# A change to a kernel

A Trainium2 kernel in raw Bass. Each change is traced through the code before it is run; then its result is given, and at the end why.

## The inputs

The reference program's inputs, by name, type and shape:

~~~text
x: float32 [32, 128, 512]
cond_1024: float32 [32, 512]
L0_cond_Wx: float32 [512, 2048]
L0_cond_Wh: float32 [512, 2048]
L0_cond_b: float32 [2048]
L1_cond_W_z: float32 [512, 512]
L1_cond_U_z: float32 [512, 512]
L1_cond_C_z: float32 [512, 512]
L1_cond_b_z: float32 [512]
L1_cond_W_r: float32 [512, 512]
L1_cond_U_r: float32 [512, 512]
L1_cond_C_r: float32 [512, 512]
L1_cond_b_r: float32 [512]
L1_cond_W: float32 [512, 512]
L1_cond_U: float32 [512, 512]
L1_cond_C: float32 [512, 512]
L1_cond_b: float32 [512]
~~~

## The kernel

This version passes the check below. Parts that the changes do not touch are left out, as marked.

~~~python
import concourse.bass as bass
from concourse import mybir
from contextlib import ExitStack
def lstm_then_gru(nc, x, cond, wx, wh, b0, w_z, u_z, c_z, b_z, w_r, u_r, c_r, b_r, w_h, u_h, c_h, b_h, out):
    f32 = mybir.dt.float32
    f16 = mybir.dt.float16
    bf16 = mybir.dt.bfloat16
    i32 = mybir.dt.int32
    ALU = mybir.AluOpType
    ACT = mybir.ActivationFunctionType
    AX = mybir.AxisListType
    RMAX = bass.bass_isa.ReduceOp.max
    B, T, D = x.shape
    P = 128
    K = D // P
    J = P // B
    G0 = wx.shape[1] // D
    G1 = 3
    GROUP = 4
    U = 2 * GROUP
    LAG = 2 * GROUP
    XA = 2 * GROUP
    SLAB = G0 * D
    XQ = B * T * D // P // SLAB
    HI, LO = 0, 1
    PASSES = [(HI, HI), (HI, LO), (LO, HI)]
    G_BEFORE = 8
    NS = 6
    assert T % U == 0 and J == K and GROUP * B == P
    EXPONENT = 0x7F800000
    TOP = 14
    LEAST = 2.0 ** -16
    def inverse_bits(n):
        return float((2 * 127 + n) << 23)
    def natural(a, t):
        return a[:, bass.ds(t, 1), :].rearrange("b t (j c) -> j b (t c)", j=J)
    with ExitStack() as ctx:
        def sbuf(name, shape, dt=f32):
            return ctx.enter_context(nc.sbuf_tensor(name, shape, dt))
        def psum(name, shape, dt=f32):
            return ctx.enter_context(nc.psum_tensor(name, shape, dt))
        def sem(name):
            return ctx.enter_context(nc.semaphore(name))
# ... lines 44 to 47 left out
        stage = sbuf("stage", [P, NS * SLAB])
        HALF = G1 * K * D
        ident = sbuf("ident", [P, P])
        term0 = sbuf("term0", [P, G0, D])
# ... lines 52 to 56 left out
        col = {name: sc[:, n:n + 1] for n, name in enumerate(names)}
        x_turn = sbuf("x_turn", [P, GROUP, P])
        x_nat = sbuf("x_nat", [P, GROUP, P])
        x2T = sbuf("x2T", [P, 2, 2, K, GROUP, B], f16)
        made0 = sbuf("made0", [P, G0, D])
        pre0 = sbuf("pre0", [P, GROUP, G0 * P])
        h2T = sbuf("h2T", [P, 2, P], f16)
        gates = sbuf("gates", [P, G0 * P])
# ... lines 65 to 70 left out
        h_nat = sbuf("h_nat", [P, 2, P])
        y_nat = sbuf("y_nat", [P, U, P])
        y2T = sbuf("y2T", [P, 2, 2, K, GROUP, B], f16)
        bias1 = y_nat[:, U - G1:U, :].rearrange("p s c -> p (s c)")
        def after(half, at, shape, dt=f32):
            n = 1
            for x_ in shape:
                n *= x_
            cols = n if dt == f32 else n // 2
            ap = stage[:, HALF * half + at:HALF * half + at + cols]
            if dt != f32:
                ap = ap.bitcast(dt)
            return (ap.rearrange("p (a b) -> p a b", a=shape[0]) if len(shape) == 2 else ap), at + cols
        made1, at = after(1, 0, [G1, D])
        pre1, at = after(1, at, [GROUP, G1 * P])
        term1, at = after(1, at, [G1, D])
        g2T, at = after(0, 0, [2, P], f16)
        rg2T, at = after(0, at, [2, P], f16)
        zr, at = after(0, at, [2 * P])
        rg, at = after(0, at, [P])
        keep, at = after(0, at, [P])
        cand1, at = after(0, at, [P])
        zc = rg
        g_nat = sbuf("g_nat", [P, 2, P])
        o_nat = sbuf("o_nat", [P, 2, P])
        h0T = o_nat[:, 0, :]
        ps_gates, ps_gru = (psum(f"ps_{a}", [P, 4 * P]) for a in ("gates", "gru"))
        ps_made0, ps_made1 = (psum(f"ps_{a}", [P, D]) for a in ("made0", "made1"))
        ps_x, ps_h, ps_y, ps_g = (psum(f"ps_{a}", [P, 4 * P]) for a in "xhyg")
# ... lines 100 to 108 left out
        x_turn_in = [sem(f"x_turn_in{n}") for n in range(GROUP)]
        x_in = [sem(f"x_in{n}") for n in range(GROUP)]
        term1_in = sem("term1_in")
        pre0_in = [sem(f"pre0_in{n}") for n in range(GROUP)]
        pre1_in = [sem(f"pre1_in{n}") for n in range(GROUP)]
# ... lines 114 to 134 left out
        w1_split = sem("w1_split")
        u1_hi = sem("u1_hi")
        u1_split = sem("u1_split")
        bias1_sum = sem("bias1_sum")
        h0T_sb = sem("h0T_sb")
        cond_ps = sem("cond_ps")
        xT_ps = sem("xT_ps")
        xT_hi = sem("xT_hi")
        xT_sb = sem("xT_sb")
        gates_ps = sem("gates_ps")
# ... lines 145 to 152 left out
        h_done = sem("h_done")
        hT_ps = sem("hT_ps")
        hT_hi = sem("hT_hi")
        hT_lo = sem("hT_lo")
# ... lines 157 to 160 left out
        made0_ps = sem("made0_ps")
        made0_sb = sem("made0_sb")
# ... lines 163 to 171 left out
        cand1_sum = sem("cand1_sum")
        cand1_done = sem("cand1_done")
        zc_done = sem("zc_done")
        g_done = sem("g_done")
        gT_ps = sem("gT_ps")
        gT_hi = sem("gT_hi")
        gT_lo = sem("gT_lo")
        o_done = sem("o_done")
        made1_ps = sem("made1_ps")
        made1_sb = sem("made1_sb")
        block = ctx.enter_context(nc.Block())
        def ticks(eng, tick):
            for n in range(U):
                tick(n, n, 0, True, False, n)
            with eng.Fori(1, T // U - 1) as i:
                for n in range(U):
                    tick(U * i + n, n, i, True, True, None)
            for t in range(T - U, T + LAG):
                tick(t, t % U, t // U, t < T, True, t)
        def slab(q):
            return stage[:, SLAB * (q % NS):SLAB * (q % NS) + SLAB]
        def staged(half, g):
            return stage[:, HALF * half + K * D * g:HALF * half + K * D * (g + 1)].rearrange("p (k n) -> p k n", k=K)
        def to_natural(eng, pre, made, q, gates, done):
            for j in range(J):
                eng.dma_start(pre[B * j:B * j + B, q, :].rearrange("b (g c) -> b g c", g=gates),
                              made[B * q:B * q + B, :, P * j:P * j + P]).then_inc(done, 16)
        @block.sync
        def _(sp):
            sp.dma_start(h_nat[:, 1, :], cond.rearrange("b (j c) -> j b c", j=J)).then_inc(h0_in, 16)
            for k in range(K):
                sp.dma_start(slab(k), wx[P * k:P * k + P, :]).then_inc(wx_in[k], 16)
            for q in range(GROUP):
                sp.dma_start(x_turn[:, q, :], natural(x, q)).then_inc(x_turn_in[q], 16)
                sp.dma_start(x_nat[:, q, :], natural(x, q)).then_inc(x_in[q], 16)
            for k in range(K):
# ... lines 208 to 225 left out
            def turn_load(m, slot):
                sp.dma_start(x_turn[:, slot, :], natural(x, m)).then_inc(x_turn_in[slot], 16)
            for m in range(GROUP, XA):
                sp.wait_ge(xT_ps, m - GROUP + 1)
                turn_load(m, m % GROUP)
            sp.wait_ge(made0_sb, G0)
            for q in range(GROUP):
                to_natural(sp, pre0, made0, q, G0, pre0_in[q])
            def tick(t, n, i, has_lstm, has_gru, static):
                s, q = t - LAG, n % GROUP
                if has_lstm and (static is None or static + XA < T):
                    sp.wait_ge(xT_ps, t + XA - GROUP + 1)
                    turn_load(t + XA, q)
                if static == 1:
                    sp.wait_ge(cond_ps, 1)
                    for g, u in enumerate((u_z, u_r, u_h)):
                        sp.dma_start(staged(0, g), u.rearrange("(k p) n -> p k n", p=P)).then_inc(u1_in[g], 16)
                if static == 3:
                    sp.wait_ge(w1_split, G1)
                    sp.wait_ge(bias1_sum, 1)
                    for r in range(GROUP):
                        for j in range(J):
                            sp.dma_start(term1[B * r:B * r + B, :, P * j:P * j + P],
                                         bias1[B * j:B * j + B, :].rearrange("b (g c) -> b g c", g=G1)
                                         ).then_inc(term1_in, 16)
                if q == GROUP - 1 and (static is None or static + 1 < T):
                    sp.wait_ge(made0_sb, G0 + t + 1)
                    for r in range(GROUP):
                        to_natural(sp, pre0, made0, r, G0, pre0_in[r])
                if static is None or GROUP <= static < T + GROUP:
                    if q == GROUP - 1:
                        sp.wait_ge(made1_sb, G1 * (2 * i + n // GROUP))
                        for r in range(GROUP - 1):
                            to_natural(sp, pre1, made1, r, G1, pre1_in[r])
                        if has_gru:
                            sp.wait_ge(cand1_sum, s + 1)
                        to_natural(sp, pre1, made1, q, G1, pre1_in[q])
                if has_gru:
                    sp.wait_ge(o_done, s + 3)
                    sp.dma_start(natural(out, s), o_nat[:, n % 2, :]).then_inc(out_done[n % 2], 16)
                if has_lstm and (static is None or static + GROUP < T):
                    sp.wait_ge(y_done, t + 1)
                    sp.dma_start(x_nat[:, q, :], natural(x, t + GROUP)).then_inc(x_in[q], 16)
# ... lines 269 to 272 left out
        def _(pool):
            for n in range(2):
                pool.sem_inc(out_done[n], 16)
            pool.sem_inc(o_done, 2)
            nc.gpsimd.memset(ident[:], 0.0).then_inc(zeroed, 1)
            pool.wait_ge(zeroed, 1)
            nc.gpsimd.affine_select(out=ident[:], in_=ident[:], compare_op=ALU.not_equal, fill=1.0, base=0,
                                    pattern=[[-1, P]], channel_multiplier=1).then_inc(consts, 1)
            def all_partitions(count, c0, c1):
                pool.wait_ge(raw_done, count)
                nc.gpsimd.partition_all_reduce(top[:, c0:c1], raw[:, c0:c1], P, RMAX).then_inc(top_done, 1)
            all_partitions(1, 0, 1)
            all_partitions(2, 1, 2)
            all_partitions(3, 2, 4)
            def tick(t, n, i, has_lstm, has_gru, static):
                q = n % GROUP
                if static == 3:
                    all_partitions(4, 4, 5)
                if static == 6:
                    all_partitions(5, 5, 6)
                if has_gru:
                    s = t - LAG
                    pool.wait_ge(g_done, s + 2)
                    pool.wait_ge(y_done, s + 1)
                    pool.wait_ge(out_done[n % 2], 16 * (U // 2 * (i - 1) + n // 2 + 1))
                    nc.gpsimd.tensor_tensor(o_nat[:, n % 2, :], y_nat[:, n, :], g_nat[:, n % 2, :], ALU.add
                                            ).then_inc(o_done, 1)
                if has_lstm:
                    pool.wait_ge(h_done, t + 1)
                    if has_gru:
                        pool.wait_ge(o_done, s + 3)
                        pool.wait_ge(yT_ps, s + 1)
                    if static is not None and static == U - G1:
                        pool.wait_ge(term1_in, 16 * GROUP * J)
                    pool.wait_ge(x_in[q], 16 * (2 * i + n // GROUP + 1))
                    nc.gpsimd.tensor_tensor(y_nat[:, n, :], x_nat[:, q, :], h_nat[:, n % 2, :], ALU.add
                                            ).then_inc(y_done, 1)
            ticks(pool, tick)
        @block.scalar
        def _(act):
# ... lines 313 to 321 left out
            for k in range(K):
                act.wait_ge(wx_in[k], 16)
                nc.scalar.activation(wx2[:, LO, k, :], slab(k), ACT.Abs, accum_out=sums[:, k:k + 1]
                                     ).then_inc(wx_abs, 1)
            for k in range(K):
                act.wait_ge(wh_in[k], 16)
                nc.scalar.activation(wh2[:, LO, k, :], slab(K + k), ACT.Abs, accum_out=sums[:, K + k:K + k + 1]
                                     ).then_inc(wh_abs, 1)
            for q in range(XQ):
                act.wait_ge(xs_in[q], 16)
                nc.scalar.activation(slab(2 * K + q), slab(2 * K + q), ACT.Abs,
                                     accum_out=sums[:, 2 * K + q:2 * K + q + 1]).then_inc(x_abs, 1)
            def by_k(ps):
                return ps[:, 0:P].rearrange("p (k b) -> p k b", k=K)
            act.wait_ge(scales0, 1)
            act.wait_ge(hT_ps, 1)
            nc.scalar.mul(h2T[:, HI, :], ps_h[:, 0:P], col["a_h"]).then_inc(hT_hi, 1)
            for m in range(XA):
                act.wait_ge(xT_ps, m + 1)
                nc.scalar.mul(x2T[:, m // GROUP, HI, :, m % GROUP, :], by_k((ps_x, ps_y)[m % 2]), col["a_x"]
                              ).then_inc(xT_hi, 1)
            def prepare(t):
                for t_abs, half, w2, arrived, summed, scaled, a, his, c in (
                        (2, 1, w12, w1_in, w1_abs, scale_w, "a_w", w1_hi, 2 * K + XQ),
                        (5, 0, u12, u1_in, u1_abs, scale_u, "a_u", u1_hi, 2 * K + XQ + G1)):
                    if t == t_abs:
                        for g in range(G1):
                            act.wait_ge(arrived[g], 16)
                            nc.scalar.activation(w2[:, LO, :, g, :], staged(half, g), ACT.Abs,
                                                 accum_out=sums[:, c + g:c + g + 1]).then_inc(summed, 1)
                    if t == t_abs + 1:
                        act.wait_ge(scaled, 1)
                        for g in range(G1):
                            nc.scalar.mul(w2[:, HI, :, g, :], staged(half, g), col[a]).then_inc(his, 1)
            def tick(t, n, i, has_lstm, has_gru, static):
                s, q, parity = t - LAG, n % GROUP, n // GROUP
                if static is not None:
                    prepare(static)
                if has_lstm:
                    act.wait_ge(cand0_sum, t + 1)
                    nc.scalar.activation(cand0[:], gates[:, 3 * P:4 * P], ACT.Tanh).then_inc(cand0_done, 1)
                    act.wait_ge(ifo_sum, t + 1)
                    nc.scalar.activation(ifo, ifo, ACT.Sigmoid).then_inc(ifo_done, 1)
                if has_gru:
                    act.wait_ge(zr_sum, s + 1)
                    nc.scalar.activation(zr, zr, ACT.Sigmoid).then_inc(zr_done, 1)
                if has_lstm:
                    act.wait_ge(cell_done, t + 1)
                    nc.scalar.activation(tanh_c[:], cell[:], ACT.Tanh).then_inc(tanh_c_done, 1)
                if static is None or 1 <= static <= T:
                    act.wait_ge(yT_ps, t)
                    nc.scalar.mul(y2T[:, (n - 1) % U // GROUP, HI, :, (n - 1) % GROUP, :], by_k(ps_y), col["a_y"]
                                  ).then_inc(yT_hi, 1)
                if has_gru:
                    act.wait_ge(cand1_sum, s + 1)
                    nc.scalar.activation(cand1, cand1, ACT.Tanh).then_inc(cand1_done, 1)
                if has_lstm and static != T - 1:
                    act.wait_ge(hT_ps, t + 2)
                    nc.scalar.mul(h2T[:, HI, :], ps_h[:, 0:P], col["a_h"]).then_inc(hT_hi, 1)
                if has_gru and static != T + LAG - 1:
                    act.wait_ge(gT_ps, s + 1)
                    nc.scalar.mul(g2T[:, HI, :], ps_g[:, 0:P], col["a_g"]).then_inc(gT_hi, 1)
                if has_lstm and (static is None or static + XA < T):
                    act.wait_ge(xT_ps, t + XA + 1)
                    nc.scalar.mul(x2T[:, parity, HI, :, q, :], by_k(ps_x), col["a_x"]).then_inc(xT_hi, 1)
            ticks(act, tick)
        @block.vector
        def _(dve):
            nc.vector.memset(cell[:], 0.0).then_inc(states_zeroed, 1)
            nc.vector.memset(g_nat[:, 1, :], 0.0).then_inc(g_done, 1)
            nc.vector.memset(col["dummy"], 0.0).then_inc(states_zeroed, 1)
            nc.vector.memset(col["a_g"], 2.0 ** TOP).then_inc(states_zeroed, 1)
            links = [0]
            def link(instruction):
                links[0] += 1
                instruction.then_inc(link_done, 1)
                dve.wait_ge(link_done, links[0])
            def factor(name, bound, n=TOP):
                link(nc.vector.tensor_scalar(col["work"], bound, LEAST, None, ALU.max))
                link(nc.vector.tensor_scalar(col["work"].bitcast(i32), col["work"].bitcast(i32), EXPONENT, None,
                                             ALU.bitwise_and))
                link(nc.vector.tensor_scalar(col[name].bitcast(i32), col["work"].bitcast(i32), -1.0, inverse_bits(n),
                                             ALU.mult, ALU.add))
            def undo(name, a, b, done=None):
                link(nc.vector.tensor_tensor(col["work"], col[a], col[b], ALU.mult))
                last = nc.vector.tensor_scalar(col[name].bitcast(i32), col["work"].bitcast(i32), -1.0, inverse_bits(0),
                                               ALU.mult, ALU.add)
                if done is None:
                    link(last)
                else:
                    last.then_inc(done, 1)
            def hi_part(hi, value, scale):
                return nc.vector.tensor_scalar(hi, value, scale, None, ALU.mult)
            def lo_part(lo, value, scale, hi):
                return nc.vector.scalar_tensor_tensor(lo, value, scale, hi, ALU.mult, ALU.subtract)
            def take_out(made, ps, term, r, done):
                nc.vector.scalar_tensor_tensor(made, ps[:], col[r], term, ALU.mult, ALU.add).then_inc(done, 1)
            def by_k(ps):
                return ps[:, 0:P].rearrange("p (k b) -> p k b", k=K)
            dve.wait_ge(h0_in, 16)
            link(nc.vector.tensor_reduce(raw[:, 3:4], h_nat[:, 1, :], AX.X, ALU.max, apply_absolute_value=True))
            dve.wait_ge(hT_ps, 1)
            nc.vector.tensor_copy(h0T, ps_h[:, 0:P]).then_inc(h0T_sb, 1)
            for n, (w2, summed, his, split, name) in enumerate(((wx2, wx_abs, wx_hi, wx_split, "a_wx"),
                                                                (wh2, wh_abs, wh_hi, wh_split, "a_wh"))):
# ... lines 427 to 430 left out
                for k in range(K):
                    hi_part(w2[:, HI, k, :], slab(K * n + k), col[name]).then_inc(his, 1)
                    dve.wait_ge(his, k + 1)
                    lo_part(w2[:, LO, k, :], slab(K * n + k), col[name], w2[:, HI, k, :]).then_inc(split, 1)
            dve.wait_ge(x_abs, XQ)
            nc.vector.tensor_reduce(raw[:, 2:3], sums[:, 2 * K:2 * K + XQ], AX.X, ALU.max).then_inc(raw_done, 1)
# ... lines 437 to 443 left out
            undo("r_h", "a_h", "a_wh", scales0)
            dve.wait_ge(hT_hi, 1)
            lo_part(h2T[:, LO, :], ps_h[:, 0:P], col["a_h"], h2T[:, HI, :]).then_inc(hT_lo, 1)
            for m in range(XA):
                if m == GROUP:
                    dve.wait_ge(bias0_in, 16)
                    for g in range(G0):
                        dve.wait_ge(made0_ps, g + 1)
                        take_out(made0[:, g, :], (ps_made0, ps_made1)[g % 2], term0[:, g, :], "r_x", made0_sb)
                dve.wait_ge(xT_hi, m + 1)
                lo_part(x2T[:, m // GROUP, LO, :, m % GROUP, :], by_k((ps_x, ps_y)[m % 2]), col["a_x"],
                        x2T[:, m // GROUP, HI, :, m % GROUP, :]).then_inc(xT_sb, 1)
            def prepare(t):
                if t == 2:
                    dve.wait_ge(cond_ps, 1)
                    dve.wait_ge(bias1_in, 16 * G1 * J)
                    nc.vector.tensor_tensor(bias1, ps_gru[:, 0:G1 * P], bias1, ALU.add).then_inc(bias1_sum, 1)
                for t_split, c, half, w2, summed, scaled, a, r, other, his, split in (
                        (3, 4, 1, w12, w1_abs, scale_w, "a_w", "r_y", "a_y", w1_hi, w1_split),
                        (6, 5, 0, u12, u1_abs, scale_u, "a_u", "r_g", "a_g", u1_hi, u1_split)):
                    if t == t_split:
                        dve.wait_ge(summed, G1)
                        c0 = 2 * K + XQ + G1 * (c - 4)
                        nc.vector.tensor_reduce(raw[:, c:c + 1], sums[:, c0:c0 + G1], AX.X, ALU.max
                                                ).then_inc(raw_done, 1)
                        dve.wait_ge(top_done, c)
                        factor(a, top[:, c:c + 1])
                        undo(r, other, a, scaled)
                        for g in range(G1):
                            dve.wait_ge(his, g + 1)
                            lo_part(w2[:, LO, :, g, :], staged(half, g), col[a], w2[:, HI, :, g, :]
                                    ).then_inc(split, 1)
                if t == 6:
                    dve.wait_ge(u1_split, G1)
                    nc.vector.memset(g2T[:, HI, :], 0.0).then_inc(gT_hi, 1)
                    nc.vector.memset(g2T[:, LO, :], 0.0).then_inc(gT_lo, 1)
            def tick(t, n, i, has_lstm, has_gru, static):
                s, q, parity = t - LAG, n % GROUP, n // GROUP
                group = 2 * i + parity
                old_g, new_g = g_nat[:, (n + 1) % 2, :], g_nat[:, n % 2, :]
                if static is not None:
                    prepare(static)
                if has_lstm:
                    dve.wait_ge(gates_ps, t + 1)
                    dve.wait_ge(pre0_in[q], 16 * J * (group + 1))
                    nc.vector.scalar_tensor_tensor(gates[:, 3 * P:4 * P], ps_gates[:, 3 * P:4 * P], col["r_h"],
                                                   pre0[:, q, 3 * P:4 * P], ALU.mult, ALU.add).then_inc(cand0_sum, 1)
                    nc.vector.scalar_tensor_tensor(ifo, ps_gates[:, 0:3 * P], col["r_h"],
                                                   pre0[:, q, 0:3 * P], ALU.mult, ALU.add).then_inc(ifo_sum, 1)
                    dve.wait_ge(ifo_done, t + 1)
                    nc.vector.tensor_tensor(ig[:], ifo[:, 0:P], cand0[:], ALU.mult).then_inc(ig_done, 1)
# ... lines 495 to 499 left out
                    nc.vector.tensor_tensor(cell[:], ig[:], fc[:], ALU.add).then_inc(cell_done, 1)
                if has_gru:
                    dve.wait_ge(gru_ps, s + 1)
                    dve.wait_ge(pre1_in[q], 16 * J * (group - LAG // GROUP + 1))
                    dve.wait_ge(g_done, s + 1)
                    nc.vector.scalar_tensor_tensor(zr, ps_gru[:, 0:2 * P], col["r_g"], pre1[:, q, 0:2 * P],
                                                   ALU.mult, ALU.add).then_inc(zr_sum, 1)
                if has_lstm:
# ... lines 508 to 510 left out
                    nc.vector.tensor_tensor(h_nat[:, n % 2, :], ifo[:, 2 * P:3 * P], tanh_c[:], ALU.mult
                                            ).then_inc(h_done, 1)
                if has_gru:
                    dve.wait_ge(zr_done, s + 1)
# ... lines 515 to 517 left out
                    dve.wait_ge(rgT_ps, s + 1)
                    hi_part(rg2T[:, HI, :], ps_g[:, 0:P], col["a_g"]).then_inc(rgT_hi, 1)
                    dve.wait_ge(rgT_hi, s + 1)
                    lo_part(rg2T[:, LO, :], ps_g[:, 0:P], col["a_g"], rg2T[:, HI, :]).then_inc(rgT_lo, 1)
                if static is None or 1 <= static <= T:
                    m = (n - 1) % U
                    dve.wait_ge(yT_hi, t)
                    lo_part(y2T[:, m // GROUP, LO, :, m % GROUP, :], by_k(ps_y), col["a_y"],
                            y2T[:, m // GROUP, HI, :, m % GROUP, :]).then_inc(yT_sb, 1)
                if has_lstm and (static is None or static + GROUP < T):
                    dve.wait_ge(made0_ps, G0 + t + 1)
                    for r in range(GROUP):
                        dve.wait_ge(pre0_in[r], 16 * J * (group + 1))
                    take_out(made0[:, q, :], ps_made0, term0[:, q, :], "r_x", made0_sb)
                if has_gru:
                    dve.wait_ge(hh_ps, s + 1)
                    nc.vector.scalar_tensor_tensor(cand1, ps_gru[:, 2 * P:3 * P], col["r_g"],
                                                   pre1[:, q, 2 * P:3 * P], ALU.mult, ALU.add).then_inc(cand1_sum, 1)
                    dve.wait_ge(cand1_done, s + 1)
                    nc.vector.tensor_tensor(zc, zr[:, 0:P], cand1, ALU.mult).then_inc(zc_done, 1)
                    dve.wait_ge(zc_done, s + 1)
                    dve.wait_ge(keep_done, s + 1)
                    dve.wait_ge(o_done, s + 1)
                    nc.vector.tensor_tensor(new_g, zc, keep, ALU.subtract).then_inc(g_done, 1)
                if has_lstm and static != T - 1:
                    dve.wait_ge(hT_hi, t + 2)
                    lo_part(h2T[:, LO, :], ps_h[:, 0:P], col["a_h"], h2T[:, HI, :]).then_inc(hT_lo, 1)
                if has_gru and static != T + LAG - 1:
                    dve.wait_ge(gT_hi, s + 2)
                    lo_part(g2T[:, LO, :], ps_g[:, 0:P], col["a_g"], g2T[:, HI, :]).then_inc(gT_lo, 1)
                if has_lstm and (static is None or static + XA < T):
                    dve.wait_ge(xT_hi, t + XA + 1)
                    lo_part(x2T[:, parity, LO, :, q, :], by_k(ps_x), col["a_x"], x2T[:, parity, HI, :, q, :]
                            ).then_inc(xT_sb, 1)
                if q < G1 and (static is None or GROUP <= static < T + GROUP):
                    dve.wait_ge(made1_ps, G1 * (group - 1) + q + 1)
                    if static == GROUP:
                        dve.wait_ge(term1_in, 16 * GROUP * J)
                    if has_gru:
                        for r in range(GROUP):
                            dve.wait_ge(pre1_in[r], 16 * J * (group - 1))
                    take_out(made1[:, q, :], ps_made1, term1[:, q, :], "r_y", made1_sb)
            ticks(dve, tick)
        @block.tensor
        def _(pe):
            steps = [(a, b, k) for a, b in PASSES for k in range(K)]
            def recurrent(bank, lhsT, w, his, los, count):
                pe.wait_ge(his, count)
                for a, b, k in steps:
                    if a == LO and k == 0:
                        pe.wait_ge(los, count)
                    for j in range(J):
                        mm = nc.tensor.matmul(bank[B * j:B * j + B, :].rearrange("p (g c) -> p g c", c=P),
                                              lhsT[:, a, B * k:B * k + B], w(b, k, j),
                                              start=(a, b, k) == steps[0], stop=(a, b, k) == steps[-1])
                return mm
            def lstm_weights(b, k, j):
                return wh2[:, b, k, :].rearrange("p (g j c) -> p j g c", g=G0, j=J)[:, j]
            def gru_weights(g0, g1):
                return lambda b, k, j: u12[:, b, k, g0:g1, P * j:P * j + P]
            def lstm_input(bank, parity, g, first, last):
                for a, b, k in steps[first:last]:
                    mm = nc.tensor.matmul(bank[:], x2T[:, parity, a, k].rearrange("p t b -> p (t b)"),
                                          wx2[:, b, k, D * g:D * g + D],
                                          start=(a, b, k) == steps[0], stop=(a, b, k) == steps[-1])
                return mm
            def gru_input(parity, g, first, last):
                for a, b, k in steps[first:last]:
                    mm = nc.tensor.matmul(ps_made1[:], y2T[:, parity, a, k].rearrange("p t b -> p (t b)"),
                                          w12[:, b, k, g, :],
                                          start=(a, b, k) == steps[0], stop=(a, b, k) == steps[-1])
                return mm
            pe.wait_ge(consts, 1)
            pe.wait_ge(h0_in, 16)
            nc.tensor.transpose(ps_h[:, 0:P], h_nat[:, 1, :], ident[:]).then_inc(hT_ps, 1)
            for m in range(XA):
                if m == GROUP:
                    pe.wait_ge(wx_split, K)
                    for g in range(G0):
                        if g >= 2:
                            pe.wait_ge(made0_sb, g - 1)
                        pe.wait_ge(xT_sb, GROUP)
                        lstm_input((ps_made0, ps_made1)[g % 2], 0, g, 0, len(steps)).then_inc(made0_ps, 1)
                pe.wait_ge(x_turn_in[m % GROUP], 16 * (m // GROUP + 1))
                if m >= 2:
                    pe.wait_ge(xT_sb, m - 1)
                nc.tensor.transpose((ps_x, ps_y)[m % 2][:, 0:P], x_turn[:, m % GROUP, :], ident[:]).then_inc(xT_ps, 1)
            def tick(t, n, i, has_lstm, has_gru, static):
                s, q, parity = t - LAG, n % GROUP, n // GROUP
                if has_lstm:
                    if static == 0:
                        pe.wait_ge(wh_split, K)
                    recurrent(ps_gates, h2T, lstm_weights, hT_hi, hT_lo, t + 1).then_inc(gates_ps, 1)
                if static == 1:
                    pe.wait_ge(c1_in, 16 * G1)
                    pe.wait_ge(h0T_sb, 1)
                    for k in range(K):
                        for j in range(J):
# ... lines 616 to 619 left out
                                start=(k == 0), stop=(k == K - 1))
                    mm.then_inc(cond_ps, 1)
                if has_gru:
                    if static is not None and s == 0:
                        pe.wait_ge(u1_split, G1)
                    recurrent(ps_gru[:, 0:2 * P], g2T, gru_weights(0, 2), gT_hi, gT_lo, s + 1).then_inc(gru_ps, 1)
                ahead = has_lstm and (static is None or static + GROUP < T)
                half = len(steps) // 2
                if ahead:
                    pe.wait_ge(made0_sb, G0 + t)
                    pe.wait_ge(xT_sb, t - q + 2 * GROUP)
                    lstm_input(ps_made0, 1 - parity, q, 0, half)
                if has_gru:
                    pe.wait_ge(rg_done, s + 1)
                    nc.tensor.transpose(ps_g[:, 0:P], rg, ident[:]).then_inc(rgT_ps, 1)
                if static is None or 1 <= static <= T:
                    pe.wait_ge(y_done, t)
                    if static == 1:
                        pe.wait_ge(xT_sb, XA)
                    else:
                        pe.wait_ge(yT_sb, t - 1)
                    nc.tensor.transpose(ps_y[:, 0:P], y_nat[:, (n - 1) % U, :], ident[:]).then_inc(yT_ps, 1)
                if ahead:
                    lstm_input(ps_made0, 1 - parity, q, half, len(steps)).then_inc(made0_ps, 1)
                if has_gru:
                    recurrent(ps_gru[:, 2 * P:3 * P], rg2T, gru_weights(2, 3), rgT_hi, rgT_lo, s + 1
                              ).then_inc(hh_ps, 1)
                feed = q < G1 and (static is None or GROUP <= static < T + GROUP)
                if feed:
                    if static == GROUP:
                        pe.wait_ge(w1_split, G1)
                    else:
                        pe.wait_ge(made1_sb, G1 * (2 * i + parity - 1) + q)
                    pe.wait_ge(yT_sb, t - q)
                    gru_input(1 - parity, q, 0, G_BEFORE)
                if has_lstm and static != T - 1:
                    pe.wait_ge(h_done, t + 1)
                    nc.tensor.transpose(ps_h[:, 0:P], h_nat[:, n % 2, :], ident[:]).then_inc(hT_ps, 1)
                if has_gru and static != T + LAG - 1:
                    pe.wait_ge(g_done, s + 2)
                    nc.tensor.transpose(ps_g[:, 0:P], g_nat[:, n % 2, :], ident[:]).then_inc(gT_ps, 1)
                if has_lstm and (static is None or static + XA < T):
                    pe.wait_ge(x_turn_in[q], 16 * (2 * i + parity + XA // GROUP + 1))
                    pe.wait_ge(xT_sb, t + XA)
                    nc.tensor.transpose(ps_x[:, 0:P], x_turn[:, q, :], ident[:]).then_inc(xT_ps, 1)
                if feed:
                    gru_input(1 - parity, q, G_BEFORE, len(steps)).then_inc(made1_ps, 1)
            ticks(pe, tick)
_INS = ['x', 'cond_1024', 'L0_cond_Wx', 'L0_cond_Wh', 'L0_cond_b',
        'L1_cond_W_z', 'L1_cond_U_z', 'L1_cond_C_z', 'L1_cond_b_z',
        'L1_cond_W_r', 'L1_cond_U_r', 'L1_cond_C_r', 'L1_cond_b_r',
        'L1_cond_W', 'L1_cond_U', 'L1_cond_C', 'L1_cond_b']
def kernel(**inputs):
# ... lines 673 to 678 left out
    for name in _INS:
        a = _np.ascontiguousarray(inputs[name])
        arrays[f"in_{name}_dram"] = a
        args.append(nc.dram_tensor(f"in_{name}_dram", a.shape, _mybir.dt.from_np(a.dtype), kind="ExternalInput").ap())
    shape = inputs['x'].shape
    out = nc.dram_tensor("out_0_dram", shape, _mybir.dt.float32, kind="ExternalOutput").ap()
# ... lines 685 to 688 left out
~~~

## The check

Each version is built for the chip and then run in the instruction-level simulator with its race detector on. The run must end, and the outputs must be finite and agree with the reference within bounds. A version can fail by a data race, a semaphore race, a deadlock, NaN or inf, wrong values, a read of memory that it has not written, or a refusal by the build. The simulator fills memory that was never written with NaN and refuses most reads of bytes that still belong to an earlier tile. The race detector takes semaphore waits and drains, with what follows from them, as order. Queue order serves between TensorE's matmuls and transposes, except in the row-tile case below; on another engine it does not order a compute instruction's write after an earlier compute instruction's read, whatever the distance. It also counts as data races, when nothing orders them, two engines on one PSUM bank and 32-partition quadrant, reads included; two matmuls from different row tiles of one tiling mode into one bank and quadrant; and two Pool instructions in which different Q7 cores both read or both write the same 16 partitions, the cores being counted from each operand's start partition. A wait on an engine's compute instruction covers its earlier compute instructions. Most reads of SBUF or PSUM bytes last written under another tensor's name are refused, padding included.

## Change 1, to the kernel above

~~~diff
--- before.py
+++ after.py
@@ -24,7 +24,8 @@
     XQ = B * T * D // P // SLAB
     HI, LO = 0, 1
     PASSES = [(HI, HI), (HI, LO), (LO, HI)]
-    G_BEFORE = 8
+    H_BEFORE = 8
+    X_BEFORE = 10
     NS = 6
     assert T % U == 0 and J == K and GROUP * B == P
     EXPONENT = 0x7F800000
@@ -58,7 +59,7 @@
         x_turn = sbuf("x_turn", [P, GROUP, P])
         x_nat = sbuf("x_nat", [P, GROUP, P])
         x2T = sbuf("x2T", [P, 2, 2, K, GROUP, B], f16)
-        made0 = sbuf("made0", [P, G0, D])
+        made0_a = sbuf("made0_a", [P, G0, D])
         pre0 = sbuf("pre0", [P, GROUP, G0 * P])
         h2T = sbuf("h2T", [P, 2, P], f16)
         gates = sbuf("gates", [P, G0 * P])
@@ -81,16 +82,20 @@
             if dt != f32:
                 ap = ap.bitcast(dt)
             return (ap.rearrange("p (a b) -> p a b", a=shape[0]) if len(shape) == 2 else ap), at + cols
-        made1, at = after(1, 0, [G1, D])
-        pre1, at = after(1, at, [GROUP, G1 * P])
+        made0_b, at = after(1, 0, [G0, D])
+        made1_a, at = after(1, at, [G1, D])
         term1, at = after(1, at, [G1, D])
-        g2T, at = after(0, 0, [2, P], f16)
+        made1_b, at = after(0, 0, [G1, D])
+        pre1, at = after(0, at, [GROUP, G1 * P])
+        g2T, at = after(0, at, [2, P], f16)
         rg2T, at = after(0, at, [2, P], f16)
         zr, at = after(0, at, [2 * P])
         rg, at = after(0, at, [P])
         keep, at = after(0, at, [P])
         cand1, at = after(0, at, [P])
         zc = rg
+        made0 = (made0_b, made0_a)
+        made1 = (made1_a, made1_b)
         g_nat = sbuf("g_nat", [P, 2, P])
         o_nat = sbuf("o_nat", [P, 2, P])
         h0T = o_nat[:, 0, :]
@@ -230,9 +235,9 @@
                 turn_load(m, m % GROUP)
             sp.wait_ge(made0_sb, G0)
             for q in range(GROUP):
-                to_natural(sp, pre0, made0, q, G0, pre0_in[q])
+                to_natural(sp, pre0, made0_a, q, G0, pre0_in[q])
             def tick(t, n, i, has_lstm, has_gru, static):
-                s, q = t - LAG, n % GROUP
+                s, q, parity = t - LAG, n % GROUP, n // GROUP
                 if has_lstm and (static is None or static + XA < T):
                     sp.wait_ge(xT_ps, t + XA - GROUP + 1)
                     turn_load(t + XA, q)
@@ -248,18 +253,20 @@
                             sp.dma_start(term1[B * r:B * r + B, :, P * j:P * j + P],
                                          bias1[B * j:B * j + B, :].rearrange("b (g c) -> b g c", g=G1)
                                          ).then_inc(term1_in, 16)
+                if static == U - 1:
+                    sp.wait_ge(u1_split, G1)
+                if q == GROUP - 1 and (static is None or GROUP <= static < T + GROUP):
+                    sp.wait_ge(made1_sb, G1 * (2 * i + parity))
+                    for r in range(2):
+                        to_natural(sp, pre1, made1[1 - parity], r, G1, pre1_in[r])
                 if q == GROUP - 1 and (static is None or static + 1 < T):
                     sp.wait_ge(made0_sb, G0 + t + 1)
-                    for r in range(GROUP):
-                        to_natural(sp, pre0, made0, r, G0, pre0_in[r])
-                if static is None or GROUP <= static < T + GROUP:
-                    if q == GROUP - 1:
-                        sp.wait_ge(made1_sb, G1 * (2 * i + n // GROUP))
-                        for r in range(GROUP - 1):
-                            to_natural(sp, pre1, made1, r, G1, pre1_in[r])
-                        if has_gru:
-                            sp.wait_ge(cand1_sum, s + 1)
-                        to_natural(sp, pre1, made1, q, G1, pre1_in[q])
+                    to_natural(sp, pre0, made0[1 - parity], 0, G0, pre0_in[0])
+                if q < GROUP - 1 and has_lstm and (static is None or static >= GROUP):
+                    to_natural(sp, pre0, made0[parity], q + 1, G0, pre0_in[q + 1])
+                if q < 2 and has_gru:
+                    sp.wait_ge(g_done, s + 1)
+                    to_natural(sp, pre1, made1[parity], q + 2, G1, pre1_in[q + 2])
                 if has_gru:
                     sp.wait_ge(o_done, s + 3)
                     sp.dma_start(natural(out, s), o_nat[:, n % 2, :]).then_inc(out_done[n % 2], 16)
@@ -273,6 +280,8 @@
         def _(pool):
             for n in range(2):
                 pool.sem_inc(out_done[n], 16)
+            for n in range(GROUP):
+                pool.sem_inc(pre1_in[n], 16 * J)
             pool.sem_inc(o_done, 2)
             nc.gpsimd.memset(ident[:], 0.0).then_inc(zeroed, 1)
             pool.wait_ge(zeroed, 1)
@@ -357,6 +366,11 @@
                 s, q, parity = t - LAG, n % GROUP, n // GROUP
                 if static is not None:
                     prepare(static)
+                if static == U - 1:
+                    act.wait_ge(u1_split, G1)
+                if has_gru:
+                    act.wait_ge(gT_ps, s + 1)
+                    nc.scalar.mul(g2T[:, HI, :], ps_g[:, 0:P], col["a_g"]).then_inc(gT_hi, 1)
                 if has_lstm:
                     act.wait_ge(cand0_sum, t + 1)
                     nc.scalar.activation(cand0[:], gates[:, 3 * P:4 * P], ACT.Tanh).then_inc(cand0_done, 1)
@@ -372,15 +386,12 @@
                     act.wait_ge(yT_ps, t)
                     nc.scalar.mul(y2T[:, (n - 1) % U // GROUP, HI, :, (n - 1) % GROUP, :], by_k(ps_y), col["a_y"]
                                   ).then_inc(yT_hi, 1)
-                if has_gru:
-                    act.wait_ge(cand1_sum, s + 1)
-                    nc.scalar.activation(cand1, cand1, ACT.Tanh).then_inc(cand1_done, 1)
                 if has_lstm and static != T - 1:
                     act.wait_ge(hT_ps, t + 2)
                     nc.scalar.mul(h2T[:, HI, :], ps_h[:, 0:P], col["a_h"]).then_inc(hT_hi, 1)
-                if has_gru and static != T + LAG - 1:
-                    act.wait_ge(gT_ps, s + 1)
-                    nc.scalar.mul(g2T[:, HI, :], ps_g[:, 0:P], col["a_g"]).then_inc(gT_hi, 1)
+                if has_gru:
+                    act.wait_ge(cand1_sum, s + 1)
+                    nc.scalar.activation(cand1, cand1, ACT.Tanh).then_inc(cand1_done, 1)
                 if has_lstm and (static is None or static + XA < T):
                     act.wait_ge(xT_ps, t + XA + 1)
                     nc.scalar.mul(x2T[:, parity, HI, :, q, :], by_k(ps_x), col["a_x"]).then_inc(xT_hi, 1)
@@ -449,7 +460,7 @@
                     dve.wait_ge(bias0_in, 16)
                     for g in range(G0):
                         dve.wait_ge(made0_ps, g + 1)
-                        take_out(made0[:, g, :], (ps_made0, ps_made1)[g % 2], term0[:, g, :], "r_x", made0_sb)
+                        take_out(made0_a[:, g, :], (ps_made0, ps_made1)[g % 2], term0[:, g, :], "r_x", made0_sb)
                 dve.wait_ge(xT_hi, m + 1)
                 lo_part(x2T[:, m // GROUP, LO, :, m % GROUP, :], by_k((ps_x, ps_y)[m % 2]), col["a_x"],
                         x2T[:, m // GROUP, HI, :, m % GROUP, :]).then_inc(xT_sb, 1)
@@ -473,16 +484,15 @@
                             dve.wait_ge(his, g + 1)
                             lo_part(w2[:, LO, :, g, :], staged(half, g), col[a], w2[:, HI, :, g, :]
                                     ).then_inc(split, 1)
-                if t == 6:
-                    dve.wait_ge(u1_split, G1)
-                    nc.vector.memset(g2T[:, HI, :], 0.0).then_inc(gT_hi, 1)
-                    nc.vector.memset(g2T[:, LO, :], 0.0).then_inc(gT_lo, 1)
             def tick(t, n, i, has_lstm, has_gru, static):
                 s, q, parity = t - LAG, n % GROUP, n // GROUP
                 group = 2 * i + parity
                 old_g, new_g = g_nat[:, (n + 1) % 2, :], g_nat[:, n % 2, :]
                 if static is not None:
                     prepare(static)
+                if has_gru:
+                    dve.wait_ge(gT_hi, s + 1)
+                    lo_part(g2T[:, LO, :], ps_g[:, 0:P], col["a_g"], g2T[:, HI, :]).then_inc(gT_lo, 1)
                 if has_lstm:
                     dve.wait_ge(gates_ps, t + 1)
                     dve.wait_ge(pre0_in[q], 16 * J * (group + 1))
@@ -500,7 +510,7 @@
                     nc.vector.tensor_tensor(cell[:], ig[:], fc[:], ALU.add).then_inc(cell_done, 1)
                 if has_gru:
                     dve.wait_ge(gru_ps, s + 1)
-                    dve.wait_ge(pre1_in[q], 16 * J * (group - LAG // GROUP + 1))
+                    dve.wait_ge(pre1_in[q], 16 * J * group)
                     dve.wait_ge(g_done, s + 1)
                     nc.vector.scalar_tensor_tensor(zr, ps_gru[:, 0:2 * P], col["r_g"], pre1[:, q, 0:2 * P],
                                                    ALU.mult, ALU.add).then_inc(zr_sum, 1)
@@ -524,11 +534,16 @@
                     dve.wait_ge(yT_hi, t)
                     lo_part(y2T[:, m // GROUP, LO, :, m % GROUP, :], by_k(ps_y), col["a_y"],
                             y2T[:, m // GROUP, HI, :, m % GROUP, :]).then_inc(yT_sb, 1)
+                if has_lstm and static != T - 1:
+                    dve.wait_ge(hT_hi, t + 2)
+                    lo_part(h2T[:, LO, :], ps_h[:, 0:P], col["a_h"], h2T[:, HI, :]).then_inc(hT_lo, 1)
                 if has_lstm and (static is None or static + GROUP < T):
                     dve.wait_ge(made0_ps, G0 + t + 1)
+                    if static == GROUP:
+                        dve.wait_ge(w1_split, G1)
                     for r in range(GROUP):
-                        dve.wait_ge(pre0_in[r], 16 * J * (group + 1))
-                    take_out(made0[:, q, :], ps_made0, term0[:, q, :], "r_x", made0_sb)
+                        dve.wait_ge(pre0_in[r], 16 * J * (1 if static is not None and static < GROUP else group))
+                    take_out(made0[1 - parity][:, q, :], ps_made0, term0[:, q, :], "r_x", made0_sb)
                 if has_gru:
                     dve.wait_ge(hh_ps, s + 1)
                     nc.vector.scalar_tensor_tensor(cand1, ps_gru[:, 2 * P:3 * P], col["r_g"],
@@ -539,12 +554,6 @@
                     dve.wait_ge(keep_done, s + 1)
                     dve.wait_ge(o_done, s + 1)
                     nc.vector.tensor_tensor(new_g, zc, keep, ALU.subtract).then_inc(g_done, 1)
-                if has_lstm and static != T - 1:
-                    dve.wait_ge(hT_hi, t + 2)
-                    lo_part(h2T[:, LO, :], ps_h[:, 0:P], col["a_h"], h2T[:, HI, :]).then_inc(hT_lo, 1)
-                if has_gru and static != T + LAG - 1:
-                    dve.wait_ge(gT_hi, s + 2)
-                    lo_part(g2T[:, LO, :], ps_g[:, 0:P], col["a_g"], g2T[:, HI, :]).then_inc(gT_lo, 1)
                 if has_lstm and (static is None or static + XA < T):
                     dve.wait_ge(xT_hi, t + XA + 1)
                     lo_part(x2T[:, parity, LO, :, q, :], by_k(ps_x), col["a_x"], x2T[:, parity, HI, :, q, :]
@@ -553,17 +562,18 @@
                     dve.wait_ge(made1_ps, G1 * (group - 1) + q + 1)
                     if static == GROUP:
                         dve.wait_ge(term1_in, 16 * GROUP * J)
-                    if has_gru:
+                    if static is None or static >= 2 * GROUP:
                         for r in range(GROUP):
                             dve.wait_ge(pre1_in[r], 16 * J * (group - 1))
-                    take_out(made1[:, q, :], ps_made1, term1[:, q, :], "r_y", made1_sb)
+                    take_out(made1[1 - parity][:, q, :], ps_made1, term1[:, q, :], "r_y", made1_sb)
             ticks(dve, tick)
         @block.tensor
         def _(pe):
             steps = [(a, b, k) for a, b in PASSES for k in range(K)]
-            def recurrent(bank, lhsT, w, his, los, count):
-                pe.wait_ge(his, count)
-                for a, b, k in steps:
+            def recurrent(bank, lhsT, w, his, los, count, first=0, last=len(steps)):
+                if first == 0:
+                    pe.wait_ge(his, count)
+                for a, b, k in steps[first:last]:
                     if a == LO and k == 0:
                         pe.wait_ge(los, count)
                     for j in range(J):
@@ -581,8 +591,8 @@
                                           wx2[:, b, k, D * g:D * g + D],
                                           start=(a, b, k) == steps[0], stop=(a, b, k) == steps[-1])
                 return mm
-            def gru_input(parity, g, first, last):
-                for a, b, k in steps[first:last]:
+            def gru_input(parity, g):
+                for a, b, k in steps:
                     mm = nc.tensor.matmul(ps_made1[:], y2T[:, parity, a, k].rearrange("p t b -> p (t b)"),
                                           w12[:, b, k, g, :],
                                           start=(a, b, k) == steps[0], stop=(a, b, k) == steps[-1])
@@ -607,7 +617,14 @@
                 if has_lstm:
                     if static == 0:
                         pe.wait_ge(wh_split, K)
-                    recurrent(ps_gates, h2T, lstm_weights, hT_hi, hT_lo, t + 1).then_inc(gates_ps, 1)
+                    recurrent(ps_gates, h2T, lstm_weights, hT_hi, hT_lo, t + 1, 0, H_BEFORE)
+                if has_gru:
+                    pe.wait_ge(g_done, s + 1)
+                    nc.tensor.transpose(ps_g[:, 0:P], g_nat[:, (n + 1) % 2, :], ident[:]).then_inc(gT_ps, 1)
+                if has_lstm:
+                    recurrent(ps_gates, h2T, lstm_weights, hT_hi, hT_lo, t + 1, H_BEFORE).then_inc(gates_ps, 1)
+                if static == U - 1:
+                    pe.wait_ge(u1_split, G1)
                 if static == 1:
                     pe.wait_ge(c1_in, 16 * G1)
                     pe.wait_ge(h0T_sb, 1)
@@ -620,15 +637,12 @@
                                 start=(k == 0), stop=(k == K - 1))
                     mm.then_inc(cond_ps, 1)
                 if has_gru:
-                    if static is not None and s == 0:
-                        pe.wait_ge(u1_split, G1)
                     recurrent(ps_gru[:, 0:2 * P], g2T, gru_weights(0, 2), gT_hi, gT_lo, s + 1).then_inc(gru_ps, 1)
                 ahead = has_lstm and (static is None or static + GROUP < T)
-                half = len(steps) // 2
                 if ahead:
                     pe.wait_ge(made0_sb, G0 + t)
                     pe.wait_ge(xT_sb, t - q + 2 * GROUP)
-                    lstm_input(ps_made0, 1 - parity, q, 0, half)
+                    lstm_input(ps_made0, 1 - parity, q, 0, X_BEFORE)
                 if has_gru:
                     pe.wait_ge(rg_done, s + 1)
                     nc.tensor.transpose(ps_g[:, 0:P], rg, ident[:]).then_inc(rgT_ps, 1)
@@ -639,31 +653,25 @@
                     else:
                         pe.wait_ge(yT_sb, t - 1)
                     nc.tensor.transpose(ps_y[:, 0:P], y_nat[:, (n - 1) % U, :], ident[:]).then_inc(yT_ps, 1)
+                if has_lstm and static != T - 1:
+                    pe.wait_ge(h_done, t + 1)
+                    nc.tensor.transpose(ps_h[:, 0:P], h_nat[:, n % 2, :], ident[:]).then_inc(hT_ps, 1)
                 if ahead:
-                    lstm_input(ps_made0, 1 - parity, q, half, len(steps)).then_inc(made0_ps, 1)
+                    lstm_input(ps_made0, 1 - parity, q, X_BEFORE, len(steps)).then_inc(made0_ps, 1)
                 if has_gru:
                     recurrent(ps_gru[:, 2 * P:3 * P], rg2T, gru_weights(2, 3), rgT_hi, rgT_lo, s + 1
                               ).then_inc(hh_ps, 1)
-                feed = q < G1 and (static is None or GROUP <= static < T + GROUP)
-                if feed:
+                if has_lstm and (static is None or static + XA < T):
+                    pe.wait_ge(x_turn_in[q], 16 * (2 * i + parity + XA // GROUP + 1))
+                    pe.wait_ge(xT_sb, t + XA)
+                    nc.tensor.transpose(ps_x[:, 0:P], x_turn[:, q, :], ident[:]).then_inc(xT_ps, 1)
+                if q < G1 and (static is None or GROUP <= static < T + GROUP):
                     if static == GROUP:
                         pe.wait_ge(w1_split, G1)
                     else:
                         pe.wait_ge(made1_sb, G1 * (2 * i + parity - 1) + q)
                     pe.wait_ge(yT_sb, t - q)
-                    gru_input(1 - parity, q, 0, G_BEFORE)
-                if has_lstm and static != T - 1:
-                    pe.wait_ge(h_done, t + 1)
-                    nc.tensor.transpose(ps_h[:, 0:P], h_nat[:, n % 2, :], ident[:]).then_inc(hT_ps, 1)
-                if has_gru and static != T + LAG - 1:
-                    pe.wait_ge(g_done, s + 2)
-                    nc.tensor.transpose(ps_g[:, 0:P], g_nat[:, n % 2, :], ident[:]).then_inc(gT_ps, 1)
-                if has_lstm and (static is None or static + XA < T):
-                    pe.wait_ge(x_turn_in[q], 16 * (2 * i + parity + XA // GROUP + 1))
-                    pe.wait_ge(xT_sb, t + XA)
-                    nc.tensor.transpose(ps_x[:, 0:P], x_turn[:, q, :], ident[:]).then_inc(xT_ps, 1)
-                if feed:
-                    gru_input(1 - parity, q, G_BEFORE, len(steps)).then_inc(made1_ps, 1)
+                    gru_input(1 - parity, q).then_inc(made1_ps, 1)
             ticks(pe, tick)
 _INS = ['x', 'cond_1024', 'L0_cond_Wx', 'L0_cond_Wh', 'L0_cond_b',
         'L1_cond_W_z', 'L1_cond_U_z', 'L1_cond_C_z', 'L1_cond_b_z',
~~~

### Trace

1. Hunks in order.
- `G_BEFORE` becomes `H_BEFORE = 8` and `X_BEFORE = 10`.
- `made0` becomes the pair (`made0_b`, `made0_a`) and `made1` the pair (`made1_a`, `made1_b`); `made0_b`, `made1_a`, `term1` lie in half 1 of `stage`, while `made1_b`, `pre1`, `g2T`, `rg2T`, `zr`, `rg`, `keep`, `cand1` lie in half 0.
- SP: a u1_split wait at tick 7; `pre0` and `pre1` transfers spread over ticks.
- Pool: `pre1_in[n]` starts at 16·J.
- ACT and DVE: the g split moves to the tick's start, h split earlier, cand1 later; the memsets of `g2T` go.
- DVE: changed waits on `pre0_in` and `pre1_in`.
- PE: gates split at step 8 around the g transpose; h transpose ahead of the second x half; `gru_input` whole at the end.

2. Shapes. `GROUP * B == P` gives B=32, so J=K=4 and D=512. From the uses of `gates`, G0=4. SLAB=2048 and `stage` is 12288 columns; HALF=3·4·512=6144. Half 1: made0_b 0–2048, made1_a –3584, term1 –5120. Half 0: made1_b 0–1536, pre1 –3072, g2T –3200, rg2T –3328, zr –3584, rg –3712, keep –3840, cand1 –3968. Both fit. `made0_a` replaces `made0` at equal size, so the total does not grow.

3. Do new tenants of half 1 overwrite w staging too early? At static 0–3 parity is 0, so `made0[1 - parity]` is made0_a. At static 4 it becomes made0_b, and `if static == GROUP: dve.wait_ge(w1_split, G1)` precedes the write. Each `lo_part` waited on ACT's `his`, so ACT's reads are covered too. made1_a is first written later in that tick. term1 follows SP's own w1_split wait at static 3. That ordering is explicit.

4. Half 0 holds U until tick 6. SP writes pre1 first at tick 7, after `sp.wait_ge(u1_split, G1)`. ACT writes g2T HI at tick 8 after its tick 7 wait. DVE writes made1_b at tick 8 (parity 0, index 1), and its direct u1_split wait is gone. However, tick 8 starts with `dve.wait_ge(gT_hi, s + 1)`, and ACT passed u1_split before that increment. The same chain covers g2T LO, zr and rg.

5. made0 against its readers. Group G writes the data of group G+1 over those of group G-1. pre0_in counts 1 after group 0's load and G after group G-1's. Ticks 0–3 wait for 64, ticks 4–7 for 64·1, ticks 8–11 for 64·2. Over ticks 8–11 the victim is made0_a with group 1, whose four transfers leave at tick 3 (r=0) and ticks 4, 5, 6. Exact. In a middle group 5 the wait is 64·5, which includes group 4's transfer.

6. pre0 against DVE's reads. At q=3 SP waits `made0_sb, G0 + t + 1`; DVE's take_out at tick t follows its reads of all four slots of that group. Slots 1–3 go out in the next three ticks, after the same wait. Each slot arrives before its use: slot 1 at q=0 for q=1, and so on. Last group: made0_sb reaches 4+(T-4)=T; at t=T-5 the wait is for T. At T-1 the wait is skipped, and T-4 to T-2 still send slots 1–3.

7. pre1 counts. Pool gives 1; source group 1 (ticks 4–6) gives 2; the GRU at group 2 waits `16 * J * group`, which is 2. Source group G gives G+1, so group G+1 matches. r=0,1 leave at q=3 from `made1[1 - parity]`; r=2,3 leave at q=0,1 of the next group from `made1[parity]`, the same buffer. At the end T+3 sends r=0,1 and T+4, T+5 send r=2,3.

8. pre1 and made1 reuse. Slots 0,1 are overwritten at q=3 after made1_sb reaches 3·group, whose last increment is the take_out at q=2, behind the reads at q=0,1. Slots 2,3 wait `g_done, s + 1`; at q=0 this is step s-1 at q=3, behind all reads. made1 at group G overwrites source G-2, whose count is G-1, and the wait is `16 * J * (group - 1)`. For G=3 that is 128, met by source group 1's four transfers. At G=2 it is 64, Pool's share.

9. Can different increments meet a pre1_in wait? Pool's `sem_inc` precedes `consts`, PE waits consts before its first transpose, and SP's first pre1 DMA at tick 7 stands behind made1_sb from that chain. So Pool's 64 is ordered first. Later rounds of a slot are issued only after DVE waited on the previous round: slot 0 at q=0, slot 2 at q=2 before g_done. As the Trainium skill warns about DMAs in flight sharing a semaphore, partial counts could mix; here rounds never overlap on one semaphore, and within a round the full 64 is awaited.

10. The g path. PE transposes `g_nat[:, (n + 1) % 2, :]` after g_done s+1; at tick 8 that is slot 1, zeroed by the memset that gives g_done its first 1. gT_ps, gT_hi, gT_lo each become s+1, and every wait uses s+1 with no memset increments left. ps_g: the previous rg reads are behind rgT_lo, awaited in the last `recurrent` of tick t-1. The next rg transpose follows the gT_hi and gT_lo waits of the gru_ps recurrence. ACT and DVE do not read ps_g together, as DVE waits gT_hi. New g overwrites the slot read by the transpose of tick t-1, which DVE's gT_hi wait at t-1 covers; Pool's read is covered by `o_done, s + 1`.

11. Split accumulation. Steps 0–7 use only the HI half of `h2T`; step 8 is (LO, HI, 0), where the second call waits hT_lo. The transpose between goes to ps_g, another bank, so its clearing of written-bits cannot touch ps_gates; the PSUM page of the Trainium skill confines that clearing to the bank. x input split at 10 has only ps_y and ps_h transposes between. ps_gru: PE's g_done s+1 wait puts DVE's cand1 read of tick t-1 before the new start; hh follows rgT_hi, behind the zr read.

12. ps_h, ps_x and ps_y. The h transpose follows the hT_hi and hT_lo t+1 waits of the gates. The x transpose keeps `xT_sb, t + XA`. y keeps `yT_sb, t - 1`. Whole `gru_input` keeps made1_sb and yT_sb waits, and y2T's overwriting waits on yT_ps from a later PE instruction.

13. Deadlock in tick t. PE: gates 0–7 need hT_hi of t-1; g transpose needs g_done of t-1; gates 8–11 need hT_lo of t-1. ACT takes g, cand0, ifo, zr, tanh_c, y, h, cand1, x. PE's matching outputs are gT, gates, gru, rgT, yT, hT, made0, hh, xT, made1. DVE consumes gT_hi, gates, gru, rgT, y, h, made0, hh, x, made1. The three agree. SP's waits before each needed transfer concern ticks t-1 or earlier, or made0_sb at q=3, which needs no transfer still unissued. At tick 7 u1_split comes from tick 6. No cycle appears.

14. Left-out lines include DVE 508–510, and also 515–517 (keep, rg); nothing more is guessed about them. At the last ticks, gT increments total T, and the transposes at T+LAG-1 are consumed. `parity` is a Python integer, so indexing the pairs is legal, and SP's tick defines it.

15. Weighing: no fault was found. The riskiest new access is DVE's first write to made1_b over U staging, closed by `dve.wait_ge(gT_hi, s + 1)` through ACT's u1_split wait; next is the double-buffer reuse, closed by the pre1_in count of G-1. The forecast is that the version passes, with left-out lines the remaining doubt.

Verdict before the run: it passes the check (chance of passing: 86 in 100).

### Result

The version passed the check.

## Why change 1 passed

A near version failed with a data race:

~~~text
RaceCondition: Single-core race (core 0)
READ(stage) without proper synchronization with prior op WRITE(stage) that updates u1_in0 to 16, but this READ only waited on u1_in0 >= 0. Both are SDMA packets (numbered per (queue, engine) ring, over the whole run, in the order their producers registered them): prior is packets on HWDGE queue of SP (qSPDynamicHW) engines 0,1,2,3,4,5,6,7,8,9,10,11,12,13,14,15 (#54 on engine 0); current is packets on HWDGE queue of SP (qSPDynamicHW) engines 0,1,2,3,4,5,6,7,8,9,10,11,12,13,14,15 (#77 on engine 0): the two DMAs spray these bytes over their engines differently (or the simulator does not know whic [cut]
[cut]
~~~

From that version to this one:

~~~diff
--- before.py
+++ after.py
@@ -256,5 +256,5 @@
                 if static == U - 1:
                     sp.wait_ge(u1_split, G1)
-                if q == GROUP - 1 and (static is None or static < T + GROUP):
+                if q == GROUP - 1 and (static is None or GROUP <= static < T + GROUP):
                     sp.wait_ge(made1_sb, G1 * (2 * i + parity))
                     for r in range(2):
~~~

Half 0 of `stage` holds U from tick 1 until it is split at tick 6, and `made1_b` and `pre1` now lie in the same columns. `staged(0, 0)` covers columns 0–2048, `made1_b` 0–1536 and `pre1` 1536–3072.

The line that keeps SP out is `if q == GROUP - 1 and (static is None or GROUP <= static < T + GROUP)`. It makes tick 7 the first trip, after `sp.wait_ge(u1_split, G1)`. That trip waits for `made1_sb` ≥ 3 and reads `made1[0]`, which is `made1_a`.

The near version lacked the lower bound, so tick 3 entered too. There `2 * i + parity` is 0, the `made1_sb` wait is for 0 and holds nothing, and `made1[1 - parity]` is `made1_b`. SP thus read columns that its own tick 1 load of `u_z`, counted on `u1_in[0]`, might still be writing. The message says so: a READ of `stage` after a WRITE that updates u1_in0 to 16, having waited only for ≥ 0, both on SP's queue. It names no line, but tick 3's `to_natural` calls hold the only reads of `stage` that the diff adds, so they are the reader.

The rule is in the Trainium skill's DMA page, and the message fits it: being on one queue does not order a DMA's read after an earlier DMA's write of the same bytes; the first DMA's completion must be known before the second is issued, here through `u1_split`. Tick 3's transfers could also have overwritten U through `pre1` (the printed part of the message does not report it).

On a chip. No chip run of this version is shown, and a pass in the simulator leaves that open.

The trace in hindsight. The forecast was right. Step 4 decided it: "SP writes pre1 first at tick 7" is true and is placed after the u1_split wait. The step did not quote the `GROUP <= static` bound that makes it true, nor ask what tick 3 would read from `made1_b`; step 15 ranked DVE's write to `made1_b` as riskiest instead.

Step 11 is false in "has only ps_y and ps_h transposes between": the `rg` transpose into `ps_g` also stands between the two x parts. It is a separate tensor from `ps_made0`, so the conclusion stays. Step 13 is too narrow about SP's waits: `o_done, s + 3` and `y_done, t + 1` also concern tick t itself, and the second stands before the `x_nat` load for tick t+4. No cycle comes of it, as the pass shows.

The pass settles, for the simulator, the doubt of step 14 about the left-out lines for keep and rg.

To carry over. When buffers move onto a staging area that is still being loaded, find the first tick at which each DMA touching them is issued, checking the loop guard's lower bound and whether its semaphore wait there is for 0.
